# A change to a kernel

A Trainium2 kernel in raw Bass. Each change is traced through the code before it is run; then its result is given, and at the end why.

## The inputs

From the reference program:

~~~python
kernel_name = 'mk_conv_preact_d4_conv_nchw128_r4_88e4a0'
~~~

The reference program's inputs, by name, type and shape:

~~~text
x: float32 [16, 32, 32, 32]
L0_conv_router_w: float32 [128, 8]
L0_conv_w1: float32 [8, 128, 512]
L0_conv_w2: float32 [8, 256, 128]
L1_conv_w_om: float32 [27, 32, 3, 3]
L1_conv_b_om: float32 [27]
L1_conv_w: float32 [32, 32, 3, 3]
L1_conv_b: float32 [32]
L1_conv_gamma: float32 [32]
L1_conv_beta: float32 [32]
L1_conv_bn_mean: float32 [32]
L1_conv_bn_var: float32 [32]
L2_conv_W_enc: float32 [32, 256]
L2_conv_b_enc: float32 [256]
L2_conv_log_dt: float32 [256]
L2_conv_A_log_real: float32 [256, 4]
L2_conv_A_imag: float32 [256, 4]
L2_conv_C_real: float32 [256, 4]
L2_conv_C_imag: float32 [256, 4]
L2_conv_D: float32 [256]
L2_conv_W_glu: float32 [256, 512]
L2_conv_b_glu: float32 [512]
L2_conv_ln_gamma: float32 [256]
L2_conv_ln_beta: float32 [256]
L2_conv_W_dec: float32 [256, 32]
L2_conv_b_dec: float32 [32]
L3_conv_dw_w: float32 [32, 1, 7, 7]
L3_conv_dw_b: float32 [32]
L3_conv_ln_g: float32 [32]
L3_conv_ln_b: float32 [32]
L3_conv_w1: float32 [128, 32]
L3_conv_b1: float32 [128]
L3_conv_w2: float32 [32, 128]
L3_conv_b2: float32 [32]
L3_conv_ls: float32 [32]
~~~

## The kernel

This version passes the check below. Parts that the changes do not touch are left out, as marked.

~~~python
from contextlib import ExitStack
import numpy as np
import concourse.bass as bass
from concourse import mybir
B, C, H, W = 16, 32, 32, 32
P = 128
GI = P // C
NS = B // GI
HW = H * W
HALF = 512
EPS = 1e-5
PT = 2
NE = 8
HID = 256
TOK = (H // PT) * (W // PT)
D0 = C * PT * PT
# ... lines 17 to 25 left out
NT = HW // P
# ... lines 27 to 32 left out
JJ = 4
# ... lines 34 to 37 left out
GROUPS = (((0, 1), (2, 3)),) * 3 + (((0, 1), (2,), (3,)),)
# ... lines 39 to 42 left out
def sums(s):
    bunches = {0: ((0,), (1,), (2, 3)), NS - 1: GROUPS[NS - 1]}.get(s, ((0, 1), (2, 3)))
    return [(images, n) for images in bunches for n in range(2)]
def summed(s, m):
    return sum(len(sums(i)) for i in range(s)) + m
def tiles(s):
    return [(g, n * NJ + j, m) for m, (images, n) in enumerate(sums(s)) for j in range(NJ) for g in images]
TILES = [tiles(s) for s in range(NS)]
def last_tile(s, m):
    return max(t for t, tile in enumerate(TILES[s]) if tile[2] == m)
def place_in(s, m, g):
    images = sums(s)[m][0]
    return images.index(g) if len(images) > 1 else m % 2
def used(a, u):
    return sum(len(units(i)) // PAIR * (PAIR - 1) for i in range(a)) + u // PAIR * (PAIR - 1) + u % PAIR + 1
def pieces(a):
    return ((0, 2), (2, NJ), (NJ, NT)) if a == 0 else ((0, NJ), (NJ, NT))
# ... lines 60 to 64 left out
FOLDED = NS - 1
PARTS = FOLDED + len(GROUPS[NS - 1])
FINAL = (NS - 1, len(GROUPS[NS - 1]) - 1)
# ... lines 68 to 71 left out
def width(s):
    return HALF if s < FOLDED else frows(s) * W
def folded_in(s):
    return sum(folds(i) for i in range(FOLDED, s + 1))
def group_of(s):
    return min(s, FOLDED)
def halves(s):
    return range(2) if s < FOLDED else range(1)
def images_of(s):
    return ALL if s < FOLDED else GROUPS[FOLDED][s - FOLDED]
def nth(s, n):
    return 2 * min(s, FOLDED) + max(s - FOLDED, 0) + n
PE_TAPS = (3, 3, 11, 0, 16, 24)
READY = max(PE_TAPS[FOLDED:])
# ... lines 86 to 94 left out
    at, out = 0, {}
# ... lines 96 to 106 left out
CONSTS, NCONST = columns([
    ("ident", P), ("image_row", GI * KK), ("mean32", P), ("mean256", C),
# ... lines 109 to 118 left out
class Banks:
# ... lines 120 to 122 left out
        for name, bank in plan:
# ... lines 124 to 133 left out
    def read(self, eng, *name):
        b, k = self.where[name]
        eng.wait_ge(self.free[b], FROM + k + 1)
# ... lines 137 to 143 left out
    def wait(self, n=None):
# ... lines 145 to 183 left out
        self.at = {}
    def next(self, banks):
        k = self.at.get(banks, 0)
        self.at[banks] = k + 1
        return banks[k % len(banks)]
def bank_plan():
    plan, turns = [], Turns()
    for step in range(-1, NS + 1):
        alone = step <= 0
        third = (5, 6, 7) if step < NS - 1 else (5, 6, 7, 0, 1, 2)
        def use(banks, *names):
            plan.extend((name, turns.next(banks)) for name in names)
        for kind, *k in order(step):
# ... lines 197 to 200 left out
            elif kind == "l0_gates":
                use(small, ("turned", k[0]))
            elif kind == "l0_unit":
# ... lines 204 to 208 left out
            elif kind == "s4d":
                use(head, *(("turned_k", i) for i in range(3)))
            elif kind == "decoder":
                use(head, ("colmean",), ("constant",))
            elif kind == "l1_conv":
                use(head, *(("omc", k[0], n) for n in k[1]))
            elif kind == "l1_om":
                use(head, *(("om", k[0], n) for n in k[1]))
            elif kind == "l1_table":
                use(head, ("table", *k))
            elif kind == "turn":
                use((3,), ("sampled", *k))
            elif kind == "dcn":
                use((3,), ("dcn", *k))
            elif kind == "l2_y":
                use(third, ("y", *k))
            elif kind == "l2_g":
                use(third, ("gb", *k), ("ga", *k))
            elif kind == "l2_z":
                use(third, ("z", *k))
            elif kind == "l2_close":
                use(third, *((x, *k) for x in ("mu", "sq", "dec")))
            elif kind == "l3_head" and PE_TAPS[k[0]]:
                use(third if k[0] <= FOLDED else (4,) if k[0] < PARTS - 1 else (3,), *(("tap", k[0], n) for n in halves(k[0])))
            elif kind == "l3_sum":
                use(third, *(("mu3", k[0], n) for n in halves(k[0])))
            elif kind == "l3_center":
                use(third, *(("sq3", k[0], n) for n in halves(k[0])))
            elif kind == "l3_mlp":
# ... lines 238 to 242 left out
def head_a(a):
    parts = [("l1_norm", a)]
    if a == 0:
        parts += [("l1_rows", a)]
        for n in range(len(pieces(a))):
            parts += [(kind, a, (n,)) for kind in ("l1_conv", "l1_om", "l1_index", "l1_share")]
        return parts
    if a < SPLIT:
        parts += [("l1_conv", a, (0,)), ("l1_table", a, 0), ("l1_table", a, 1), ("l1_om", a, (0,)), ("l1_index", a, (0,))]
        parts += [("l1_table", a, t) for t in range(2, TPARTS)]
        parts += [("l1_share", a, (0,)), ("l1_conv", a, (1,)), ("l1_om", a, (1,)), ("l1_index", a, (1,))]
        return parts + [("l1_share", a, (1,))]
    parts += [("l1_conv", a, (0, 1)), ("l1_table", a, 0), ("l1_om", a, (0, 1)), ("l1_table", a, 1)]
    parts += [("l1_index", a, (0, 1)), ("l1_table", a, 2), ("l1_share", a, (0, 1))]
    return parts + [("l1_table", a, t) for t in range(3, TPARTS)]
def order_b(s):
    parts = []
    for t in range(NT * GI + 1):
        if t:
            parts.append((t, "turn", s, t - 1))
            m = TILES[s][t - 1][2]
            if t - 1 == last_tile(s, m):
                parts.append((t, "dcn", s, m))
        if t < NT * GI:
# ... lines 267 to 270 left out
    parts, due = [("l2_y", s, cs[0], d) for d in range(NB2)], []
# ... lines 272 to 281 left out
def order_l3(s):
    parts = [("l3_head", s)]
# ... lines 284 to 291 left out
    return parts + [(kind, s, n) for n in halves(s) for kind in ("l3_mlp", "l3_add")]
WEIGHT = dict(l2_y=3.5, l2_g=3.5, l2_z=1, l2_close=3, l0_unit=2.6, tap=1.4, pe_tap=1, l3_sum=4, l3_center=4, l3_scale=3,
              l3_mlp=6, l1_conv=8)
def spread(parts, places):
    out, parts = [], list(parts)
    for lo, hi, n in places:
        some, parts = parts[:n], parts[n:]
        total, at = sum(WEIGHT.get(x[0], 1) for x in some), 0
# ... lines 300 to 303 left out
    assert not parts
    return out
def heads(s):
    return [("l0_head", s), ("l0_spread", s), ("l0_route", s)]
def laid(step):
    g = PL.__getitem__
    last = NS - 1
    parts = order_b(step)
    def put(more, *places):
        nonlocal parts
        parts += spread(more, places if len(places) > 1 else [(*places[0], len(more))])
    if step == 0:
        put(units_a(1), (0, g("u1")))
        put([("l0_collect", 1), ("l0_shares", 2)], (g("u1"), g("u1") + .2))
        put([("l0_tail", 1)] + head_a(1), (g("t1"), g("h1")))
        put(units_a(2), (g("u2"), g("c2")))
        put([("l0_collect", 2)], (g("c2"), g("c2") + .1))
        put([("l0_tail", 2)] + head_a(2), (g("t2"), g("h2")))
        put([("decoder",)], (g("h2") + .1, g("h2") + .2))
        put(heads(1), (max(g("r3"), g("h2") + .2), max(g("u3"), g("h2") + .7)))
        put(units_a(3), (max(g("u3"), g("h2") + .7), g("c30")))
    if step in (1, 2):
        a = last_pass(step + 1)
        put(units_a(a), (max(0, g("route2") - 31.8), max(g("ub"), g("route2") - 31), 4), (g("ub"), g("uc"), 7), (g("uc"), g("c3"), len(units_a(a)) - 11))
    if step < last:
        a = last_pass(step + 1)
        o = "" if step else "0"
        put([("l0_collect", a)], (g("c3" if step else "c30") + .1, g("c3" if step else "c30") + .2))
        put([("l0_tail", a)] + head_a(a), (g("tail" + o), g("tail" + o) + .3, 2), (g("tail" + o) + .9, g("headend" + o), len(head_a(a)) - 1))
    if step < last - 1:
        at = max(g("route"), g("headend" + o) + .1)
        put(heads(step + 2), (at, at + .1, 1), (at + .1, at + .2, 1), (max(g("route2"), at + .3), max(g("route2"), at + .3) + .1, 1))
    def layer3(s, lo, hi):
        put(order_l3(s), (lo, lo + .5, 1), (lo + .5, hi - 2.5, K7 * K7), (hi - 2, hi + .8, 7))
    z = "z" if step == last else ""
    if step:
        free = max(0, (g("a0end") if step == 1 else g("aend")) - 31.6)
        put([("l2_head", step - 1, 1)], (max(g("bhead"), free), max(g("bhead"), free) + .1))
        put(sum(order_l2(step - 1, 1, 2), []), (max(g(z + "bstart"), free + .5), g(z + "bend")))
        layer3(step - 1, g(z + "bend"), g(z + "cend"))
    z = z if step else "0"
    h, lo, hi = ("a0head", "a0start", "a0end") if step == 0 else (z + "ahead", z + "astart", z + "aend")
    put([("l2_head", step, 0)], (g(h), g(h) + .1))
    put(sum(order_l2(step, 0, 1), []), (g(lo), g(hi)))
    if step == last:
        put([("l2_head", last, 1)], (g("zchead"), g("zchead") + .1))
        put(order_l3(FOLDED)[:g("cut")], (g("zaend") + 1, 32))
        put(sum(order_l2(last, 1, 2), []), (g("zcstart"), g("zcstop")))
    return [(step * NT * GI + t, *x) for t, *x in parts]
ENTIRE = []
def order(step):
    g = PL.__getitem__
# ... lines 356 to 363 stand in the diff
        return [x[1:] for x in ENTIRE if step * NT * GI <= x[0] < (step + 1) * NT * GI]
    end = NS * NT * GI
    third, fourth = order_l3(FOLDED), order_l3(FOLDED + 1)
    taps, ends = third[g("cut"):-5], third[-5:]
    some = [(-.9, "l2_head", last, 2)] + spread(taps, [(-.5, g("b1"), len(taps))])
    some += [(g("e3") + i * g("d3"), *x) for i, x in enumerate(ends)]
    taps, ends = fourth[1:-5], fourth[-5:]
    some += [(g("c0"), *fourth[0])] + spread(taps, [(g("c1"), g("c2"), len(taps))])
    some += [(g("e4") + i * g("d4"), *x) for i, x in enumerate(ends)]
    fifth = order_l3(PARTS - 1)
    taps, ends = fifth[1:-5], fifth[-5:]
    some += [(g("f0"), *fifth[0])] + spread(taps, [(g("f1"), g("f2"), len(taps))])
    some += [(g("f3") + i * g("d5"), *x) for i, x in enumerate(ends)]
    second = sum(order_l2(last, 2, 3), [])
    some += spread(second, [(0, g("last2"), len(second))])
    some = [x for x in ENTIRE if x[0] >= end] + [(end + 1 + x[0], *x[1:]) for x in some]
    return [x[1:] for x in sorted(some, key=lambda x: x[0])]
def build(nc, x, w1, w2, w_enc, params, consts, weights, places, out):
    x_v = x.rearrange("(s b) c h w -> (b c) s (h w)", s=NS)
    out_v = out.rearrange("(s b) c h w -> (b c) s (h w)", s=NS)
    table = nc.dram_tensor("corner_table", (2 * GI * TROWS, 2 * C), F32, kind="Internal").ap()
    corners = table
    gates = nc.dram_tensor("gate_of_token", (8 * NE, P), F32, kind="Internal").ap()
    with ExitStack() as ctx:
        def sb(name, shape, dt=F32):
            return ctx.enter_context(nc.sbuf_tensor(name, shape, dt))
        def sem(name):
            return ctx.enter_context(nc.semaphore(name))
        psum = [ctx.enter_context(nc.psum_tensor(f"bank{b}", [P, HALF], F32)) for b in range(8)]
        full = [sem(f"bank{b}_full") for b in range(8)]
        free = [sem(f"bank{b}_free") for b in range(8)]
        B0 = B1 = B2 = Banks(full, free, bank_plan())
        par = sb("par", [P, NPARAM])
        cst = sb("cst", [P, NCONST])
        wts = sb("wts", [P, NWEIGHT])
        w1_sb = sb("w1_sb", [P, NE, 4, P])
        w2_sb = sb("w2_sb", [P, NE, 2, P])
        wenc = sb("wenc", [P, DM])
        def prm(name):
            a, b = PARAMS[name]
            return par[:, a:b]
        def con(name):
            a, b = CONSTS[name]
            return cst[:, a:b]
        def wt(name):
            a, b = WEIGHTS[name]
            return wts[:, a:b]
        ident = con("ident")
        w_om = wt("w_om").rearrange("p (k m) -> p k m", k=KK)
        w_dcn = wt("w_dcn").rearrange("p (b m) -> p b m", b=3)
        w_glu = wt("w_glu").rearrange("p (k m) -> p k m", k=NB2)
        w1_3 = wt("w1_3").rearrange("p (g m) -> p g m", g=GI)
        X = sb("X", [P, NS, HW])
# ... lines 417 to 434 left out
        patches = xn0[:, :].rearrange("p (a b n) -> p a b n", a=PT, b=PT)
        xpad = sb("xpad", [P, PADLEN])
        bb = sb("bb", [P, NT, OMC])
        NK = GI * KK
        NXY = 2 * NK
        cw = [sb(f"cw{i}", [P, NT, NK, 4]) for i in range(2)]
        oms = [t[:, :, :, :].rearrange("p t k a -> p (t k a)")[:, 0:NT * OMC].rearrange("p (t m) -> p t m", t=NT)
# ... lines 442 to 450 left out
        fl = sb("fl", [P, NT, 2 * NK])
        fi = fl[:, :, :].bitcast(I32)
        fr = sb("fr", [P, NT, 2 * NK])
        mk, mk1 = (xg[:, i, 0:NT * NK].rearrange("p (t k) -> p t k", t=NT) for i in range(2))
        idx = [sb(f"idx{i}", [P, NT, NK], U32) for i in range(2)]
# ... lines 456 to 471 left out
        wk = sb("wk", [P, JJ, NB2, P])
# ... lines 473 to 477 left out
        def xn2(s):
            return xn2s[1 if s == NS - 1 else 0]
# ... lines 480 to 491 left out
        at = 2 * nv + NB2 * LM * C
# ... lines 493 to 515 left out
        at = READY * P + (H // GI + K7 - 1) * PW3
# ... lines 517 to 525 left out
        def ya_(s):
            return ya if s < FOLDED else ya_f[s - FOLDED]
        def yc_(s, n):
            return yc[:, n * HALF:(n + 1) * HALF] if s < FOLDED else yc_f[:, 0:width(s)] if s < PARTS - 1 else yc_l
        def ysq_(s, n):
            return ysq[:, n * HALF:(n + 1) * HALF] if s < FOLDED else ysq_f[:, 0:width(s)] if s < PARTS - 1 else ysq_l
        def hg_(s):
            return (hg_f if FOLDED <= s < PARTS - 1 else hg)[:, :, 0:width(s)]
        def t3_(s, n):
            return t3[n][:, :] if s < FOLDED else ya_f[s - FOLDED][:, 1]
        def diag_(s, t):
            if s >= FOLDED:
# ... lines 538 to 543 left out
        def window(s, t, n=None):
            if s >= FOLDED:
                return (xp3_fv, xp3_mv, xp3_lv)[s - FOLDED][:, t // K7:t // K7 + frows(s), t % K7:t % K7 + W]
            y0, rows_ = (0, H) if n is None else (n * (H // 2), H // 2)
            return xp3_v[:, y0 + t // K7:y0 + t // K7 + rows_, t % K7:t % K7 + W]
        names = """x0_in x_in par_in wts_in w_in0 w_in1 table_zero zeros_set exp_done a_inv eps_set s1_std
            s4_done wg_done k_there dec_there
            var_ready0 var_ready1 var_ready2 var_ready3 std_ready0 std_ready1 std_ready2 std_ready3
            xn0_ready xp_in o_in max_ready exp_ready gate_ready gate_out patch_ready he_used
# ... lines 553 to 556 left out
            shift_ready u_there shift3_ready strips_set strip_there ready_set""".split()
        S = {n: sem(n) for n in names}
# ... lines 559 to 561 left out
        x_fold_in = [sem(f"x_fold_in{i}") for i in range(PARTS - FOLDED)]
# ... lines 563 to 573 left out
        def span(a, halves):
            images = PASSES[a][1]
            lo, hi = pieces(a)[halves[0]][0], pieces(a)[halves[-1]][1]
            return halves[0], slice(lo, hi), slice(images[0] * KK, (images[-1] + 1) * KK)
        def summed_up(eng, s, n):
            if PE_TAPS[s]:
                B2.read(eng, "tap", s, n)
            else:
                eng.wait_ge(S["y3_ready"], sum(len(halves(i)) for i in range(s) if not PE_TAPS[i]) + n + 1)
# ... lines 583 to 589 left out
        def spread_patches(eng, s, images):
            for dy in range(PT):
                eng.wait_ge(S["xn0_ready"], s * PT + dy + 1)
                for dx in range(PT):
                    for g in images:
                        at = (dy * PT + dx) * C
                        eng.dma_start(xp[at:at + C, g], patches[g * C:(g + 1) * C, dy, dx]).then_inc(S["xp_in"], 16)
        def collect_patches(eng, a, images, halves_):
            for i in range(len(bunches(a))):
                B0.read(eng, "out", a, i)
            for g in images:
                i = [i for i, bunch in enumerate(bunches(a)) if g in bunch][0]
                k = (g - bunches(a)[i][0]) * TOK
                for dy in halves_:
                    for dx in range(PT):
                        at = (dy * PT + dx) * C
                        eng.dma_start(patches[g * C:(g + 1) * C, dy, dx], oT[i][at:at + C, k:k + TOK])\
                           .then_inc(S["o_in"], 16)
        def run(eng, parts, end=None):
            for step in range(-1, NS + 1):
# ... lines 610 to 615 left out
        def _(sp):
            sp.dma_start(X[:, 0], x_v[:, 0]).then_inc(S["x0_in"], 16)
            sp.dma_start(par[:, :], params).then_inc(S["par_in"], 16)
            sp.dma_start(cst[:, :], consts).then_inc(S["par_in"], 16)
# ... lines 620 to 623 left out
            def loads():
# ... lines 625 to 627 left out
                sp.dma_start(X[:, 1:NS], x_v[:, 1:NS]).then_inc(S["x_in"], 16)
# ... lines 629 to 639 left out
            def l0_gates(a):
                B0.read(sp, "turned", a)
# ... lines 642 to 644 left out
                sp.dma_start(gates, turned(a)).then_inc(S["gate_out"], 16)
# ... lines 646 to 648 left out
                sp.wait_ge(S["gate_out"], 16 * (a - SPLIT + 2 if a else 1))
                l0_shares(a)
            def l0_shares(a):
# ... lines 652 to 664 left out
            def l0_collect(a):
                collect_patches(sp, a, PASSES[a][1], range(PT) if a else (0,))
            def l1_rows(a):
# ... lines 668 to 672 left out
            def l1_table(a, t):
                s, images = PASSES[a]
                if a < SPLIT:
                    B0.read(sp, "table", a, t)
# ... lines 677 to 681 left out
                if t == 0 and s > 1:
                    sp.wait_ge(S["smp_ready"], FROM + (s - 1) * NT * GI)
                B0.read(sp, "table", a, t)
                for q in tiles_of(t):
                    sp.dma_start(tables[s % 2, q], tb[:, t % TRING, q % 2]).then_inc(table_out[t % TRING], 16)
            def l2_head(s, i):
# ... lines 688 to 692 left out
                for g in GROUPS[s][i]:
                    for j in range(JJ):
                        sp.dma_start(u4[j * C:(j + 1) * C, g, LM + j:LM + j + HW],
                                     xn2(s)[g * C:(g + 1) * C, :]).then_inc(u_in[g], 16)
            def l3_head(s):
                if s < FOLDED:
# ... lines 699 to 701 left out
                if s < PARTS - 1:
                    sp.wait_ge(S["xp3_ready"], s + 1)
                else:
                    sp.wait_ge(S["x2_added"], FROM + closed(NS, 0))
                for n in range(folds(s) if s < PARTS - 1 else 0):
                    at = n * frows(s) * PW3
                    to = (xp3_f, xp3_m)[s - FOLDED][n * many:(n + 1) * many, 0:(frows(s) + K7 - 1) * PW3]
                    sp.dma_start(to, xp3[r, at:at + (frows(s) + K7 - 1) * PW3]).then_inc(S["fold_in"], 16)
                for n in range(folds(s)):
                    sp.dma_start(x_f[s - FOLDED][n * many:(n + 1) * many], X[r, FOLDED, n * width(s):(n + 1) * width(s)])\
                      .then_inc(x_fold_in[s - FOLDED], 16)
            def l3_add(s, n):
                sp.wait_ge(S["x3_ready"], nth(s, n) + 1)
                if s >= FOLDED:
                    many = P // folds(s)
                    for i in range(folds(s)):
                        sp.dma_start(out_v[rows(images_of(s)), FOLDED, i * width(s):(i + 1) * width(s)],
                                     x_f[s - FOLDED][i * many:(i + 1) * many]).then_inc(S["out_done"], 16)
# ... lines 720 to 722 left out
            run(sp, dict(l0_spread=l0_spread, l0_gates=l0_gates, l0_shares=l0_shares, l0_unit=l0_unit, l0_collect=l0_collect, l1_rows=l1_rows, l1_table=l1_table, l2_head=l2_head, l3_head=l3_head, l3_add=l3_add))
            sp.wait_ge(S["out_done"], 16 * (2 * FOLDED + folded_in(PARTS - 1)))
        @block.gpsimd
        def _(pool):
# ... lines 727 to 766 left out
            for _ in range(6):
# ... lines 768 to 829 left out
            def sample(s, t):
# ... lines 831 to 837 left out
                elif t == 0:
# ... lines 839 to 847 left out
                if s or t >= GRING:
                    pool.wait_ge(S["smp_ready"], FROM + s * NT * GI + t - GRING + 1)
# ... lines 850 to 855 left out
            pool.wait_ge(S["smp_ready"], FROM + NS * NT * GI)
            pool.memset(xp3_l, 0.0).then_inc(S["strips_set"], 1)
            for i in range(READY):
                t = K7 * K7 - READY + i
                pool.tensor_scalar(ready[:, i], ident, prm("dw")[:, t:t + 1], None, ALU.mult).then_inc(S["ready_set"], 1)
        @block.scalar
        def _(act):
# ... lines 863 to 878 left out
            act.activation(std[:, 0:1], prm("l1_var"), ACT.Sqrt, bias=epst[:, :]).then_inc(S["s1_std"], 1)
            def s4d():
# ... lines 881 to 901 left out
            def l0_unit(a, u):
# ... lines 903 to 910 left out
                elif u >= 2:
                    act.wait_ge(S["he_used"], used(a, u - 2))
                elif a and u == 0:
# ... lines 914 to 919 left out
            def l0_collect(a):
                l0_result(a, len(bunches(a)) - 1)
                if a == 0:
                    collect_patches(act, a, PASSES[a][1], range(1, PT))
            def l1_conv(a, halves):
                for n in halves:
# ... lines 926 to 945 left out
            def l1_index(a, halves):
                h, ts_, ks = span(a, halves)
# ... lines 948 to 950 left out
            def turn(s, t):
                g, j, m = TILES[s][t]
                B1.filled(act, "sampled", s, t)
                if t == 0 and s:
                    B1.filled(act, "dcn", s - 1, len(sums(s - 1)) - 1)
                elif m and j % NJ == 0:
                    B1.filled(act, "dcn", s, m - 1)
                act.activation(st[:, place_in(s, m, g), :, j % NJ * P:(j % NJ + 1) * P],
                               psum[3][:, 0:3 * P].rearrange("p (k n) -> p k n", k=3), ACT.Copy).then_inc(free[3], 1)
            def dcn(s, m):
                r = rows(sums(s)[m][0])
                b = B1.bank("dcn", s, m)
                B1.filled(act, "dcn", s, m)
                act.activation(psum[b][r, :], psum[b][r, :], ACT.Relu, bias=bi1[r, :], scale=sc1[r, :])\
                   .then_inc(S["relu_done"], 1)
            def l2_head(s, i):
                root(2, heads_done(s, i) + 1, GROUPS[s][i])
                if (s, i) == FINAL:
# ... lines 969 to 972 left out
                    for j in range(2, JJ):
                        act.activation(u4[j * C:(j + 1) * C, g, LM + j:LM + j + HW], X[r, s], ACT.Identity,
                                       bias=shift[r, 0:1], scale=rs[r, 2:3]).then_inc(S["u_there"], 1)
            def l3_head(s):
                root(3, s + 1, images_of(s))
                if s == PARTS - 1:
# ... lines 979 to 981 left out
                    for n in range(2, GI):
                        to, have = strip_of(n)
                        act.activation(to, X[r, FOLDED].rearrange("p (h w) -> p h w", w=W)[:, have], ACT.Identity,
# ... lines 985 to 992 left out
            def l2_g(s, c, d):
                if c:
                    B2.read(act, "z", s, c - 1, d)
# ... lines 996 to 1003 left out
            def l2_z(s, c, d):
                B2.read(act, "z", s, c, d)
                if c >= GI:
                    B2.filled(act, "sq", s, close_of(s, c - GI))
                elif s:
# ... lines 1009 to 1016 left out
            def l2_end(s, q):
                r = both(s, q)
                B2.read(act, "sq", s, q)
# ... lines 1020 to 1022 left out
            def pe_tap(s, t):
                if s >= FOLDED:
# ... lines 1025 to 1030 left out
                act.activation(diag_(s, t), ident, ACT.Copy, scale=prm("dw")[:, t:t + 1])\
                   .then_inc(S["diag_ready"], 1)
            def l3_center(s):
                for n in halves(s):
                    B2.read(act, "mu3", s, n)
                    act.activation(ysq_(s, n), yc_(s, n), ACT.Square).then_inc(S["ysq_ready"], 1)
                for n in halves(s):
# ... lines 1038 to 1040 left out
                for n in halves(s):
                    B2.read(act, "sq3", s, n)
                    act.activation(ysq_(s, n), ysq_(s, n), ACT.Exp, scale=-0.5).then_inc(S["rstd3_ready"], 1)
            def l3_scale(s):
                for n in halves(s):
# ... lines 1046 to 1061 left out
            run(act, dict(s4d=s4d, l0_head=lambda s: root(0, s + 1), l0_spread=l0_spread, l0_route=l0_route,
                          l0_unit=l0_unit, l0_collect=l0_collect, l1_norm=lambda a: root(1, a + 1, PASSES[a][1]), l1_conv=l1_conv, l1_table=l1_table,
                          l1_index=l1_index, turn=turn, dcn=dcn, l2_head=l2_head, l2_y=l2_y, l2_g=l2_g, l2_z=l2_z,
# ... lines 1065 to 1067 left out
        def _(dve):
# ... lines 1069 to 1081 left out
            dve.wait_ge(S["s1_std"], 1)
# ... lines 1083 to 1090 left out
            def decoder():
# ... lines 1092 to 1105 left out
                B0.read(dve, "colmean")
                B0.read(dve, "constant")
            def load_conv():
                dve.wait_ge(S["wts_in"], 48)
                dve.wait_ge(S["x_in"], 16)
                ch.did(tt(bb[:, :, :], bb[:, :, :], prm("b_om").unsqueeze(1).to_broadcast([P, NT, OMC]), ALU.add))
# ... lines 1112 to 1121 left out
            def l0_head(s):
                mean, r = norm(s, 0, s + 1)
                grid = X[:, s].rearrange("p (h a w b) -> p a b h w", h=H // PT, a=PT, b=PT)
                for dy in range(PT):
                    ts(patches[:, dy].rearrange("p b (h w) -> p b h w", h=H // PT), grid[:, dy], mean, r,
                       ALU.subtract, ALU.mult).then_inc(S["xn0_ready"], 1)
            def l0_route(s):
# ... lines 1129 to 1134 left out
                B0.read(dve, "router", s)
# ... lines 1136 to 1167 left out
            def l0_unit(a, u):
# ... lines 1169 to 1173 left out
                B0.read(dve, "gate", a, u)
# ... lines 1175 to 1178 left out
            def l0_tail(a):
                s, images = PASSES[a]
                r = rows(images)
                xv = X[r, s].rearrange("p (h a w b) -> p h a b w", a=PT, b=PT, w=W // PT)
                dve.wait_ge(S["o_in"], sum(len(PASSES[i][1]) for i in range(a + 1)) * PT * PT * 16)
                for dy in range(PT):
                    xd = xv[:, :, dy].rearrange("p h b w -> p b h w")
                    ch.did(tt(xd, xd, patches[r, dy].rearrange("p b (h w) -> p b h w", h=H // PT), ALU.add))
# ... lines 1187 to 1198 left out
            def l1_rows(a):
# ... lines 1200 to 1206 left out
            def l1_om(a, halves):
                h, tt_, ks = span(a, halves)
                for n in halves:
# ... lines 1210 to 1214 left out
                for n in halves:
                    B0.read(dve, "om", a, n)
                pos = own(a, om(a)[:, tt_, 0:NXY], 2)
                ts(pos, pos, 0.0, float(H + 1), ALU.max, ALU.min).then_inc(S["om_ready"], 1)
            def l1_index(a, halves):
                h, at, ks = span(a, halves)
# ... lines 1221 to 1238 left out
            def l1_share(a, halves):
                h, at, ks = span(a, halves)
# ... lines 1241 to 1251 left out
            def sample(s, t):
                g, j, m = TILES[s][t]
                i = t % GRING
                dve.wait_ge(gathered[i], (s * (NT * GI // GRING) + t // GRING + 1) * 16 * KK)
                rows = gt[:, i].rearrange("p k a c -> p (k a) c")
                images, n = sums(s)[m]
# ... lines 1258 to 1262 left out
                at = (j % NJ * len(images) + images.index(g)) * KK * 4
# ... lines 1264 to 1268 left out
                if t >= 2:
                    B1.filled(dve, "sampled", s, t - 2)
                elif s:
                    B1.filled(dve, "sampled", s - 1, NT * GI + t - 2)
                tt(sm[:, t % 2, 0:KK * C].rearrange("p (k c) -> p k c", k=KK), gt[:, i, :, 0], gt[:, i, :, 1],
                   ALU.add).then_inc(S["smp_ready"], 1)
            def dcn(s, m):
                images, n = sums(s)[m]
# ... lines 1277 to 1279 left out
                b = B1.bank("dcn", s, m)
                tt(xh, xh, psum[b][r, :], ALU.add).then_inc(free[b], 1)
            def l2_head(s, i):
                r = rows(GROUPS[s][i])
                images = GROUPS[s][i]
                n = max(m for m, (some, half) in enumerate(sums(s)) if some[-1] <= images[-1])
                B1.read(dve, "dcn", s, n)
                mean, rstd = norm(s, 2, heads_done(s, i) + 1, images)
                if (s, i) == FINAL:
# ... lines 1289 to 1291 left out
                    for j in range(2):
                        ts(u4[j * C:(j + 1) * C, g, LM + j:LM + j + HW], X[r, s], mean, rstd, ALU.subtract, ALU.mult)\
                            .then_inc(S["u_there"], 1)
                    return
                if s < NS - 1:
                    if s or i:
                        B2.filled(dve, "sq", *((s, i - 1) if i else (s - 1, len(GROUPS[s - 1]) - 1)))
                    for g in images if s else ():
                        dve.wait_ge(u_in[g], FROM + s * 16 * JJ)
                ts(xn2(s)[r, :], X[r, s], mean, rstd, ALU.subtract, ALU.mult).then_inc(S["u_ready"], 1)
            def l2_g(s, c, d):
                B2.read(dve, "ga", s, c, d)
                stt(out=tg[:, d], in0=tg[:, d], scalar=1.0, in1=ae[:, d], op0=ALU.add, op1=ALU.mult)\
                    .then_inc(S["glu_done"], 1)
            def l2_z(s, c, d):
# ... lines 1307 to 1311 left out
                elif s:
# ... lines 1313 to 1318 left out
            def l2_var(s, q):
# ... lines 1320 to 1322 left out
                B2.read(dve, "mu", s, q)
                tt(var2[r, :], psum[b][r, :], musq[r, :], ALU.subtract).then_inc(free[b], 1)
            def l2_end(s, q):
# ... lines 1326 to 1334 left out
                B2.read(dve, "dec", s, q)
                stt(out=x1, in0=var2[r, :], scalar=dconst[r, 0:1], in1=x1, op0=ALU.add, op1=ALU.add)\
                    .then_inc(S["x2_added"], 1)
            def l3_head(s):
                r, at = rows(images_of(s)), group_of(s)
                dve.wait_ge(S["x2_added"], FROM + (closed(s + 1, 0) if s < FOLDED else closed(at, s - FOLDED + 1)))
                mean, rstd = norm(at, 3, s + 1, images_of(s))
                if s == PARTS - 1:
# ... lines 1343 to 1353 left out
            def tap(s, t):
# ... lines 1355 to 1358 left out
                if t == 0:
                    if s < FOLDED:
                        dve.wait_ge(S["xp3_ready"], s + 1)
                    elif s < PARTS - 1:
# ... lines 1363 to 1366 left out
                elif t == 1:
                    op = ts(y, win, weight, None, ALU.mult)
                else:
                    if last[a]:
                        ch.wait(last[a])
                    op = stt(out=y, in0=win, scalar=weight, in1=y, op0=ALU.mult, op1=ALU.add)
                last[a] = ch.did(op)
            def l3_sum(s):
                y = ya_(s)
                ch.wait()
                if not PE_TAPS[s]:
                    for n in halves(s):
                        h = slice(n * width(s), (n + 1) * width(s))
                        tt(y[:, 0, h], y[:, 0, h], y[:, 1, h], ALU.add).then_inc(S["y3_ready"], 1)
                    return
                ch.then(tt(y[:, 0], y[:, 0], y[:, 1], ALU.add))
                for n in halves(s):
                    h = slice(n * width(s), (n + 1) * width(s))
                    B2.filled(dve, "tap", s, n)
                    b = B2.bank("tap", s, n)
                    tt(y[:, 0, h], y[:, 0, h], psum[b][:, 0:width(s)], ALU.add).then_inc(free[b], 1)
            def l3_center(s):
                for n in halves(s):
                    h = slice(n * width(s), (n + 1) * width(s))
                    B2.filled(dve, "mu3", s, n)
                    summed_up(dve, s, n)
                    b = B2.bank("mu3", s, n)
                    tt(yc_(s, n), ya_(s)[:, 0, h], psum[b][:, 0:width(s)], ALU.subtract).then_inc(free[b], 1)
            def l3_scale(s):
                for n in halves(s):
                    dve.wait_ge(S["rstd3_ready"], nth(s, n) + 1)
                    B2.read(dve, "mu3", s, n)
                    tt(yc_(s, n), yc_(s, n), ysq_(s, n), ALU.mult).then_inc(S["yz_ready"], 1)
            def l3_add(s, n):
                B2.read(dve, "mlp", s, n)
                if s < FOLDED:
                    xh = X[:, s, n * HALF:(n + 1) * HALF]
                else:
                    xh = x_f[s - FOLDED]
                    dve.wait_ge(x_fold_in[s - FOLDED], 16 * folds(s))
                tt(xh, xh, t3_(s, n), ALU.add).then_inc(S["x3_ready"], 1)
            def restart():
                ch.restart()
                last[:] = 0, 0
            run(dve, dict(load_conv=load_conv, decoder=decoder, l0_head=l0_head, l0_route=l0_route,
                          l0_gates=l0_gates, l0_gated=l0_gated, l0_unit=l0_unit, l0_tail=l0_tail, l1_norm=l1_norm, l1_rows=l1_rows, l1_om=l1_om, l1_index=l1_index, l1_share=l1_share,
                          sample=sample, dcn=dcn, l2_head=l2_head, l2_g=l2_g, l2_z=l2_z, l2_var=l2_var,
                          l2_end=l2_end, l3_head=l3_head, tap=tap, l3_sum=l3_sum, l3_center=l3_center,
                          l3_scale=l3_scale, l3_add=l3_add), end=restart)
        @block.tensor
        def _(pe):
            mm = pe.matmul
# ... lines 1419 to 1424 stand in the diff
                w_dec = wt("w_dec").rearrange("p (d c) -> p d c", d=NB2)
                pe.wait_ge(S["wg_done"], 1)
                b = B0.bank("colmean")
                B0.vacant(pe, "colmean")
                for d in range(NB2):
                    op = mm(psum[b][:, 0:C], con("mean256")[:, 0:1].to_broadcast([P, P]), wg2[:, d], start=d == 0,
                            stop=d == NB2 - 1)
                op.then_inc(full[b], 1)
                b = B0.bank("constant")
                B0.vacant(pe, "constant")
                for d in range(NB2):
                    for g in range(GI):
                        op = mm(psum[b][g * C:(g + 1) * C, 0:1], w_dec[:, d], prm("ln2_b")[:, d:d + 1], start=d == 0,
                                stop=d == NB2 - 1)
                op.then_inc(full[b], 1)
            def s4d():
                pe.wait_ge(S["s4_done"], 1)
                for t in range(JJ):
                    b = B0.bank("turned_k", t // 2)
                    if t % 2 == 0:
                        B0.vacant(pe, "turned_k", t // 2)
                    for d in range(NB2):
                        op = pe.transpose(psum[b][:, (t % 2 * NB2 + d) * P:(t % 2 * NB2 + d + 1) * P],
                                          kw[:, d, t * JJ:(t + 1) * JJ].rearrange("p j s -> p (j s)"), ident)
                    if t % 2:
                        op.then_inc(full[b], 1)
                b = B0.bank("turned_k", 2)
                B0.vacant(pe, "turned_k", 2)
                for d in range(NB2):
# ... lines 1454 to 1465 stand in the diff
                B0.vacant(pe, "turned", a)
                pe.transpose(psum[b][0:8 * NE, 0:P], gate[:, :, :].rearrange("p t e -> p (t e)"), ident)\
                  .then_inc(full[b], 1)
            def l0_h(a, u):
                images, e, h = units(a)[u]
                w = len(images) * TOK
                if a == 0 and u in (0, NE):
                    pe.wait_ge(S[f"w_in{u // NE}"], 32)
# ... lines 1474 to 1479 stand in the diff
                mm(psum[b][:, 0:w], w1_sb[:, e, h], xg[:, u // 2 % 2, 0:w], start=True, stop=True).then_inc(full[b], 1)
            def l0_out(a, u):
                images, e, h = units(a)[u]
                w = len(images) * TOK
                B0.read(pe, "value", a, u)
                first, last = u % PAIR == 0, u % PAIR == PAIR - 1
                if first:
                    B0.vacant(pe, "out", a, u // PAIR)
                mm(psum[2][:, 0:w], w2_sb[:, e, h], he[:, u % 2, 0:w], start=first, stop=last)\
                    .then_inc(full[2] if last else S["he_used"], 1)
            def l1_table(a, t):
                pe.wait_ge(S["xpad_ready"], a + 1)
                B0.vacant(pe, "table", a, t)
                b = B0.bank("table", a, t)
                for side in range(2):
                    for q in tiles_of(t):
                        at, to = q * P + side * PW, (side * 2 + q % 2) * P
# ... lines 1497 to 1502 stand in the diff
                    b = B0.bank("omc", a, n)
                    lo, hi = pieces(a)[n]
                    for k in range(KK):
                        y0, y1 = lo * (P // W) + k // 3, hi * (P // W) + k // 3
                        op = mm(psum[b][0:OMC, 0:(hi - lo) * P], w_om[:, k],
                                xpad_v[:, y0:y1, k % 3:k % 3 + W], start=k == 0, stop=k == KK - 1)
                    op.then_inc(full[b], 1)
            def l1_om(a, halves):
                for n in halves:
                    B0.read(pe, "omc", a, n)
                    B0.vacant(pe, "om", a, n)
                    b = B0.bank("om", a, n)
                    lo, hi = pieces(a)[n]
                    for t in range(hi - lo):
                        at = (lo + t) * P
                        op = pe.transpose(psum[b][:, t * OMC:(t + 1) * OMC], omt[0:OMC, at:at + P],
                                          ident[0:OMC, 0:OMC])
                    op.then_inc(full[b], 1)
            def turn(s, t):
                pe.wait_ge(S["smp_ready"], FROM + s * NT * GI + t + 1)
                B1.vacant(pe, "sampled", s, t)
# ... lines 1524 to 1529 stand in the diff
                images, n = sums(s)[m]
                for t in range(last_tile(s, m) - len(images) + 1, last_tile(s, m) + 1):
                    B1.read(pe, "sampled", s, t)
                for k in range(3):
                    for g in images:
# ... lines 1535 to 1540 stand in the diff
                    pe.wait_ge(S["u_there"], JJ)
                elif n == 0:
                    pe.wait_ge(u_in[g], FROM + (s + 1) * 16 * JJ)
                B2.vacant(pe, "y", s, c, d)
                b = B2.bank("y", s, c, d)
                for t in range(JJ):
                    at = LM + n * HALF - JJ * t
                    op = mm(psum[b][:, :], wk[:, t, d], u4[:, g, at:at + HALF], start=t == 0,
                            stop=t == JJ - 1 and n > 0)
                if n == 0:
                    op = mm(psum[b][:, 0:LM], corr[:, d], ident[0:LM, 0:LM], start=False, stop=True)
                op.then_inc(full[b], 1)
            def l2_g(s, c, d):
                B2.read(pe, "y", s, c, NB2 - 1)
                B2.read(pe, "y", s, c, 0)
                for kind, col in (("gb", DM), ("ga", 0)):
                    name = (kind, s, c, d)
                    B2.vacant(pe, *name)
                    for k in range(NB2):
                        op = mm(psum[B2.bank(*name)][:, :], w_glu[:, k, col + d * P:col + (d + 1) * P],
                                yg[:, c % 2, k], start=k == 0, stop=k == NB2 - 1)
                    op.then_inc(full[B2.bank(*name)], 1)
            def l2_z(s, c, d):
                n, g = unit(s, c)
                b = B2.bank("z", s, c, d)
                B2.vacant(pe, "z", s, c, d)
                r, at = slice(d * C, (d + 1) * C), LM + d + n * HALF
                mm(psum[b][:, :], wenc[r, d * P:(d + 1) * P], u4[r, g, at:at + HALF], start=True, stop=True)\
                    .then_inc(full[b], 1)
            def l2_close(s, q):
                cs = closing(s, q)
                pe.wait_ge(S["sq_ready"], (s * 8 + cs[-1] + 1) * NB2)
                B2.read(pe, "z", s, cs[-1], NB2 - 1)
                for kind, weight, src in (("mu", None, rb), ("sq", None, sqb), ("dec", wdp, rb)):
                    b = B2.bank(kind, s, q)
                    B2.vacant(pe, kind, s, q)
                    for d in range(NB2):
                        for c in cs:
                            g = strip(s, c)
                            lhs = weight[:, d] if weight is not None else con("mean256")[:, 0:C]
                            op = mm(psum[b][g * C:(g + 1) * C, :], lhs, src[:, slot(s, c), d], start=d == 0,
                                    stop=d == NB2 - 1)
                    op.then_inc(full[b], 1)
            def pe_tap(s, t):
                many = PE_TAPS[s]
                i = t - (K7 * K7 - many)
                if i == 0:
                    if s < FOLDED:
                        pe.wait_ge(S["xp3_ready"], s + 1)
                    elif s < PARTS - 1:
                        pe.wait_ge(S["fold_in"], 16 * folded_in(s))
                    else:
                        pe.wait_ge(S["strip_there"], GI)
                    for n in halves(s):
                        B2.vacant(pe, "tap", s, n)
                if s < FOLDED:
                    pe.wait_ge(S["diag_ready"], sum(PE_TAPS[:s]) + i + 1)
                else:
                    pe.wait_ge(S["ready_set"], t - (K7 * K7 - READY) + 1)
                for n in halves(s):
                    op = mm(psum[B2.bank("tap", s, n)][:, 0:width(s)], diag_(s, t), window(s, t, n),
                            start=i == 0, stop=i == many - 1)
                    if i == many - 1:
                        op.then_inc(full[B2.bank("tap", s, n)], 1)
# ... lines 1605 to 1610 stand in the diff
                    B2.vacant(pe, "mu3", s, n)
# ... lines 1612 to 1629 stand in the diff
                    B2.read(pe, "hid", s, n, g)
                for g in range(GI):
                    op = mm(psum[b][g * C:(g + 1) * C, 0:width(s)], wt("w2_3"), hg_(s)[:, g], start=True, stop=True)
                op.then_inc(full[b], 1)
            def l0_unit(a, u):
                if u < len(units(a)):
                    l0_h(a, u)
                if u:
                    l0_out(a, u - 1)
            run(pe, dict(load_conv=load_conv, s4d=s4d, decoder=decoder, l0_route=l0_route,
                         l0_gates=l0_gates, l0_unit=l0_unit, l1_conv=l1_conv, l1_om=l1_om, l1_table=l1_table, turn=turn, dcn=dcn,
                         l2_y=l2_y, l2_g=l2_g, l2_z=l2_z, l2_close=l2_close, pe_tap=pe_tap, l3_sum=l3_sum,
                         l3_center=l3_center, l3_mlp=l3_mlp))
def shape_constants():
    c = np.zeros((P, NCONST), np.float32)
    def put(name, a):
        lo, hi = CONSTS[name]
        c[:, lo:hi] = a.reshape(P, hi - lo)
    put("ident", np.eye(P, dtype=np.float32))
    put("image_row", np.broadcast_to(np.repeat(np.arange(GI) * TROWS, KK).astype(np.float32), (P, GI * KK)))
    put("mean32", np.kron(np.eye(GI), np.full((C, C), 1.0 / C)).astype(np.float32))
    put("mean256", np.full((P, C), 1.0 / DM, np.float32))
    put("rank", np.broadcast_to(np.arange(NE, 0, -1).astype(np.float32), (P, NE)))
    return c
def tap_places():
    base = np.zeros((P, NT, 3, GI, KK), np.float32)
    p, t, k = np.arange(P)[:, None, None], np.arange(NT)[None, :, None], np.arange(KK)[None, None, :]
    base[:, :, 0] = (t * (P // W) + p // W + k // 3)[:, :, None]
    base[:, :, 1] = (p % W + k % 3 + 0 * t)[:, :, None]
    return base.reshape(P, NT * OMC)
def lay_out(a):
    f = {n: np.asarray(v) for n, v in a.items()}
    L0, L1, L2, L3 = (f"L{i}_conv_" for i in range(4))
    def patch(w, axis):
        w = np.moveaxis(w, axis, 0)
        w = w.reshape((C, PT, PT) + w.shape[1:])
        w = np.moveaxis(w, 0, 2)
        return np.moveaxis(w.reshape((D0,) + w.shape[3:]), 0, axis)
    w1 = patch(f[L0 + "w1"], 1).transpose(1, 0, 2).reshape(P, NE * 4 * P)
    w2 = patch(f[L0 + "w2"], 2).reshape(NE, 2, P, D0).transpose(2, 0, 1, 3).reshape(P, NE * 2 * P)
    params = np.zeros((P, NPARAM), np.float32)
    def put(name, v):
        lo, hi = PARAMS[name]
        params[:, lo:hi] = v.reshape(P, hi - lo)
    def by_image(v):
        return np.concatenate([v.reshape(C, -1)] * GI, axis=0)
    def by_state(v):
        return v.reshape(NB2, P, -1).transpose(1, 0, 2)
    for name, src in (("l1_b", L1 + "b"), ("l1_gamma", L1 + "gamma"), ("l1_beta", L1 + "beta"),
                      ("l1_mean", L1 + "bn_mean"), ("l1_var", L1 + "bn_var"), ("b_dec", L2 + "b_dec"),
                      ("dw_b", L3 + "dw_b"), ("ln3_g", L3 + "ln_g"), ("ln3_b", L3 + "ln_b"),
                      ("b2", L3 + "b2"), ("ls", L3 + "ls"), ("dw", L3 + "dw_w")):
        put(name, by_image(f[src]))
# ... lines 1683 to 1729 left out
~~~

## The check

Each version is built for the chip and then run in the instruction-level simulator with its race detector on. The run must end, and the outputs must be finite and agree with the reference within bounds. A version can fail by a data race, a semaphore race, a deadlock, NaN or inf, wrong values, a read of memory that it has not written, or a refusal by the build. The simulator fills memory that was never written with NaN and refuses most reads of bytes that still belong to an earlier tile.

## Change 1, to the kernel above

~~~diff
--- before.py
+++ after.py
@@ -356,8 +356,8 @@
     last = NS - 1
     if step < 0:
         parts = heads(0) + units_a(0) + [("load_conv",), ("l0_collect", 0), ("l0_tail", 0)] + head_a(0)
-        at = parts.index(("l1_rows", 0))
-        return parts[:at] + [("s4d",), parts[at], ("l0_shares", 1)] + parts[at + 1:]
+        at, later = parts.index(("l1_rows", 0)), parts.index(("l1_conv", 0, (1,)))
+        return parts[:at + 1] + [("l0_shares", 1)] + parts[at + 1:later] + [("s4d",)] + parts[later:]
     if not ENTIRE:
         ENTIRE.extend(sorted(sum((laid(s) for s in range(NS)), []), key=lambda x: x[0]))
     if step < NS:
@@ -1419,6 +1419,9 @@
             for started in full + free + [S["diag_used"]]:
                 pe.sem_inc(started, FROM)
             pe.wait_ge(S["par_in"], 32)
+            def keep(bank, n):
+                for _ in range(n):
+                    mm(psum[bank][:, 0:P], ident, ident, start=True, stop=True)
             def load_conv():
                 pe.wait_ge(S["wts_in"], 48)
             def decoder():
@@ -1454,12 +1457,19 @@
                     op = pe.transpose(psum[b][0:LM, d * P:(d + 1) * P], cor[:, d], ident)
                 op.then_inc(full[b], 1)
             def l0_route(s):
+                if s == 0:
+                    pe.wait_ge(S["s1_std"], 1)
+                    keep(3, 9)
+                    pe.wait_ge(S["xn0_ready"], 1)
+                    keep(3, 22)
                 pe.wait_ge(S["xp_in"], (s + 1) * GI * PT * PT * 16)
                 B0.vacant(pe, "router", s)
                 for t in range(8):
                     op = mm(psum[2][:, t * NE:(t + 1) * NE], xp[:, t // 2, t % 2 * P:(t % 2 + 1) * P],
                             prm("router"), start=True, stop=True)
                 op.then_inc(full[2], 1)
+                if s == 0:
+                    keep(3, 16)
             def l0_gates(a):
                 b = B0.bank("turned", a)
                 pe.wait_ge(S["gate_ready"], PASSES[a][0] + 1)
@@ -1474,6 +1484,10 @@
                 b = B0.bank("gate", a, u)
                 B0.vacant(pe, "gate", a, u)
                 mm(psum[b][:, 0:w], w1_sb[:, e, 2 + h], tokens(xpf, images), start=True, stop=True).then_inc(full[b], 1)
+                if (a, u) == (0, 0):
+                    keep(3, 6)
+                    pe.wait_ge(S["gate_out"], 16)
+                    keep(3, 10)
                 b = B0.bank("value", a, u)
                 pe.wait_ge(S["patch_ready"], shares_done(a, u // 2) + 1)
                 B0.vacant(pe, "value", a, u)
@@ -1497,6 +1511,10 @@
                         op = pe.transpose(psum[b][:, to:to + P], xpad[:, at:at + P], ident)
                 op.then_inc(full[b], 1)
             def l1_conv(a, halves):
+                if (a, halves) == (0, (0,)):
+                    keep(3, 28)
+                    pe.wait_ge(S["std_ready1"], 1)
+                    keep(3, 3)
                 pe.wait_ge(S["xpad_ready"], a + 1)
                 for n in halves:
                     B0.vacant(pe, "omc", a, n)
@@ -1524,6 +1542,8 @@
                 for k in range(3):
                     op = pe.transpose(psum[3][:, k * P:(k + 1) * P], sm[:, t % 2, k * P:(k + 1) * P], ident)
                 op.then_inc(full[3], 1)
+                if (s, t) == (NS - 1, NT * GI - 1):
+                    keep(4, 12)
             def dcn(s, m):
                 B1.vacant(pe, "dcn", s, m)
                 b = B1.bank("dcn", s, m)
@@ -1535,6 +1555,9 @@
                         op = mm(psum[b][g * C:(g + 1) * C, :], w_dcn[:, k], st[:, place_in(s, m, g), k], start=k == 0,
                                 stop=k == 2)
                 op.then_inc(full[b], 1)
+                if (s, m) == (NS - 1, len(sums(s)) - 1):
+                    B1.read(pe, "dcn", s, m)
+                    keep(3, 22)
             def l2_y(s, c, d):
                 n, g = unit(s, c)
                 if n == 0 and (s, g) == (FINAL[0], GROUPS[FINAL[0]][FINAL[1]][0]):
@@ -1605,6 +1628,8 @@
                 if i < many - 1 and s < FOLDED:
                     op.then_inc(S["diag_used"], 1)
             def l3_sum(s):
+                if FOLDED <= s < PARTS - 1:
+                    keep(3, 6)
                 for n in halves(s):
                     summed_up(pe, s, n)
                     b = B2.bank("mu3", s, n)
@@ -1612,18 +1637,26 @@
                     mm(psum[b][:, 0:width(s)], con("mean32"), ya_(s)[:, 0, n * width(s):(n + 1) * width(s)], start=True, stop=True)\
                         .then_inc(full[b], 1)
             def l3_center(s):
+                if s == FOLDED:
+                    keep(3, 7)
+                elif s == PARTS - 1:
+                    keep(4, 2)
                 for n in halves(s):
                     pe.wait_ge(S["ysq_ready"], nth(s, n) + 1)
                     b = B2.bank("sq3", s, n)
                     B2.vacant(pe, "sq3", s, n)
                     mm(psum[b][:, 0:width(s)], con("mean32"), ysq_(s, n), start=True, stop=True).then_inc(full[b], 1)
             def l3_mlp(s, n):
+                if s == PARTS - 1:
+                    keep(4, 14)
                 pe.wait_ge(S["yn_ready"], nth(s, n) + 1)
                 for g in range(GI):
                     b = B2.bank("hid", s, n, g)
                     B2.vacant(pe, "hid", s, n, g)
                     r = slice(g * C, (g + 1) * C)
                     mm(psum[b][:, 0:width(s)], w1_3[r, g], yc_(s, n)[r, :], start=True, stop=True).then_inc(full[b], 1)
+                if s >= FOLDED:
+                    keep(3 if s == FOLDED else 4, 9 if s == FOLDED else 5)
                 b = B2.bank("mlp", s, n)
                 B2.vacant(pe, "mlp", s, n)
                 for g in range(GI - 3, GI):
~~~

### Trace

1. Diff by hunk.
 - `order(-1)`: `("s4d",)` moves from before `l1_rows` to before `("l1_conv", 0, (1,))`. This affects the `turned_k` turns on the head banks.
 - `keep(bank, n)`: n matmuls `ident` x `ident` into `psum[bank][:, 0:P]`, start and stop set, no increment.
 - `l0_route(0)`: waits on `s1_std` and `xn0_ready`, keeps 9, 22 and 16 on bank 3.
 - `l0_h(0,0)`: 6 on bank 3, a wait `gate_out` 16, 10 more.
 - `l1_conv(0,(0,))`: 28 on bank 3, a wait `std_ready1` 1, 3 more.
 - `turn(3,31)`: 12 on bank 4.
 - last `dcn`: `B1.read`, 22 on bank 3.
 - `l3_sum` for s=3,4: 6 on bank 3.
 - `l3_center`: s=3 bank 3 (7), s=5 bank 4 (2).
 - `l3_mlp`: s=5 bank 4 (14) first; then s=3 bank 3 (9), s=4,5 bank 4 (5).

2. Operands of `keep`. `ident` is [128,128] fp32 in `cst`. The output is 128 fp32 columns, 512 B, inside one 2 KiB bank. `cst` arrives by a DMA on `par_in`, and PE has `pe.wait_ge(S["par_in"], 32)` before any handler. Legal and initialised. With start set, each such matmul clears the written bits of the whole bank on all four quadrants, per the Trainium skill's PSUM page. Columns 128 to 511 keep their data, but an open accumulation group in that bank would lose its sum. So both unread data and open groups matter.

3. Constants. NS=4, FOLDED=3, GROUPS[3] has three groups, so PARTS=6. `PE_TAPS` = (3,3,11,0,16,24). Part 4 taps use `(4,)`, part 5 taps use `(3,)`, and part 3 has none. `turn` and `dcn` use `(3,)`. `third` holds 5,6,7 and, from step 3, also 0,1,2, never 3 or 4. The tuples `small` and `head` stand in lines left out.

4. Does the list splice lose or repeat a part? Before: `parts[:at]`, s4d, l1_rows, l0_shares 1, rest. After: `parts[:at+1]` ends in l1_rows, then l0_shares 1, then `parts[at+1:later]`, s4d, `parts[later:]`. `pieces(0)` has three entries, so `("l1_conv", 0, (1,))` exists and lies after l1_rows. Each part occurs once.

5. Does the bank plan follow? `bank_plan` iterates over `order(step)`, and PE `s4d` takes its banks from `B0.bank("turned_k", ...)`; conv and om do too. The turns of `turned_k` and of conv and om of piece 0 shift, and `vacant` and `read` look them up in the same plan. Engines run the same list, so a shared order remains.

6. Who needs `s4d` early? Its result feeds `wk` and `corr`, first read in `l2_y` in step 0, still later. Could `kw` or `cor` share bytes with something that pieces 0 of `l1_om`, `l1_index` or `l1_share` write, now ahead of it? Their declarations are left out, as are the ACT lines of `s4d`. The printed `mk` view on `xg` shows that aliasing is used in this kernel. Nothing printed shows such an overlap here; it stays an open risk.

7. The waits in `l0_route(0)`. `s1_std` is raised once by ACT in its preamble (`ACT.Sqrt ... .then_inc(S["s1_std"], 1)`). `xn0_ready` is raised by DVE in `l0_head(0)`, ahead of `l0_route` in the order. The existing `xp_in` wait already needs the patches, which need `xn0_ready`. DVE itself waits `s1_std` before its parts, so neither wait adds a cycle. Both semaphores are raised by one engine each.

8. `gate_out` at `l0_h(0,0)`. Could it block for ever? SP writes `gates` in `l0_gates(0)` after `B0.read(sp, "turned", 0)`, whose PE transpose precedes unit 0. The next old wait, `patch_ready`, depends on shares taken after SP's own `gate_out` wait, so the new wait asks for nothing later. Could two DMAs fill the 16? SP waits for 16 in the a=0 case before going on, so the later gate DMA starts after the first landed. Ordered.

9. `std_ready1` before the first conv: `l1_norm(0)` stands first in `head_a(0)`, and ACT runs `root(1, a + 1, ...)` there. `xpad_ready` asked next needs the normalised rows anyway. No cycle.

10. Bank 3 in step -1. No `turn` or `dcn` has run, so no sampled data is there. If `head` contained bank 3 in the lone steps, would keep(3, 31) at the first conv hurt? With s4d moved behind it, no printed head user stands earlier in step -1, so nothing unread would be in it. At `l0_h(0,0)` the gate result is unread; only a `small` containing 3 would break it, and that tuple is not printed. The router is in `psum[2]` and `out` in `psum[2]`, both apart from 3. The first `turn(0,0)` comes later on the same PE queue, whose matmuls complete in program order.

11. `turn(3,31)` with bank 4. Tables and convs of the last pass may have used bank 4 through head. Are their readers ordered before this write? PE waited `smp_ready` for sample 31 of step 3. That sum follows the gathers, which follow the table DMAs, which follow the ACT table copies; DVE's own om reads are earlier on its queue, and ACT's omc copies are waited for by `B0.read(pe, "omc", ...)`. Part 4 taps are placed at `end + 1 + c1`, beyond this turn for any non-negative c1. Closed for the printed users.

12. Last `dcn`. m is the last of TILES[3], at t=32 of the step. ACT applies ReLU in place, then DVE adds with `.then_inc(free[b], 1)`. `B1.read(pe, "dcn", s, m)` waits for exactly that, so the 22 matmuls come after both readers. Might DVE or ACT need a later PE part first? Their `dcn` handlers stand in the same place of the common list and need `full[3]`, already attached to `op`. No cycle. `turn(3,31)` itself keeps on 4, not 3, so the three transposed blocks stay intact for ACT.

13. Tail on bank 3. `l3_sum(3)`, `l3_center(3)` and `l3_mlp(3)` keep on 3, after the last dcn provided e3 lies in the tail (`end + 1 + e3`). The other user is the part 5 tap group, open for 24 taps and unread until DVE's `l3_sum(5)`. `l3_sum(4)` also keeps on 3. Does it stand before the first part 5 tap? That needs e4 < f1 or so; the values are in `PL`, left out. Part 5 taps need `strip_there`, which follows the last `x2_added`, so they are late. From `l3_mlp(4)` on, the code turns to bank 4, consistent with taps 5 starting between.

14. Tail on bank 4. Its data is the part 4 taps, read by DVE in `l3_sum(4)` with `.then_inc(free[b], 1)`. PE's `l3_sum(4)` calls `summed_up`, which does `B2.read(eng, "tap", s, n)`. Then `l3_mlp(4)`, `l3_center(5)` and `l3_mlp(5)` come after it in the list. No `keep(4)` falls inside the taps of part 4: the s=3 calls use bank 3.

15. Full and free counts: `keep` increments nothing, so every `FROM + k` value stays valid. The extra `read` only waits.

16. Weighing. No printed line yields a fault. The riskiest new accesses are `keep(3, 22)` after the last dcn, closed by `B1.read`, and `keep(3, 6)` in `l3_sum(4)`, resting on unseen placements; the moved s4d rests on unseen aliases. The forecast is that the version passes, with wrong values the main alternative.

Verdict before the run: it passes the check (chance of passing: 77 in 100).

### Result

The version passed the check. It also gave the right result on a Trainium2 chip.

## Why change 1 passed

A near version failed with a semaphore race:

~~~text
SemaphoreRace: PE (I-10111) waits for semaphore $141 xp_in >= 16, which can be met by SP (I-62) (incremented it to 16) and also by Activation (I-4579) (incremented it to 96): on hardware the wait may pass after either.
~~~

From that version to this one:

~~~diff
--- before.py
+++ after.py
@@ -1422,5 +1422,5 @@
             def keep(bank, n):
                 for _ in range(n):
-                    mm(psum[bank][:, 0:2 * P], ident, cst[:, 0:2 * P], start=True, stop=True)
+                    mm(psum[bank][:, 0:P], ident, ident, start=True, stop=True)
             def load_conv():
                 pe.wait_ge(S["wts_in"], 48)
@@ -1460,8 +1460,7 @@
                 if s == 0:
                     pe.wait_ge(S["s1_std"], 1)
-                    keep(3, 15)
-                    for i in range(1, GI * PT * PT):
-                        pe.wait_ge(S["xp_in"], i * 16)
-                        keep(3, 1)
+                    keep(3, 9)
+                    pe.wait_ge(S["xn0_ready"], 1)
+                    keep(3, 22)
                 pe.wait_ge(S["xp_in"], (s + 1) * GI * PT * PT * 16)
                 B0.vacant(pe, "router", s)
@@ -1514,9 +1513,5 @@
             def l1_conv(a, halves):
                 if (a, halves) == (0, (0,)):
-                    keep(3, 13)
-                    for i in range(1, PT * PT + 1):
-                        pe.wait_ge(S["o_in"], i * 16)
-                        keep(3, 2)
-                    keep(3, 6)
+                    keep(3, 28)
                     pe.wait_ge(S["std_ready1"], 1)
                     keep(3, 3)
@@ -1563,12 +1558,8 @@
                 if (s, m) == (NS - 1, len(sums(s)) - 1):
                     B1.read(pe, "dcn", s, m)
-                    keep(3, 18)
+                    keep(3, 22)
             def l2_y(s, c, d):
                 n, g = unit(s, c)
                 if n == 0 and (s, g) == (FINAL[0], GROUPS[FINAL[0]][FINAL[1]][0]):
-                    if d == 0:
-                        for i in range(1, JJ):
-                            pe.wait_ge(S["u_there"], i)
-                            keep(3, 2)
                     pe.wait_ge(S["u_there"], JJ)
                 elif n == 0:
~~~

The easiest place to break was the set of new PE waits that pace `keep` in the first pass. A partial wait on a semaphore whose increments are all equal, as here, is safe only if every increment that it does not count is ordered after the wait or after the increments that it counts.

The near version waited inside a loop with `pe.wait_ge(S["xp_in"], i * 16)`. Its message says that `xp_in >= 16` can be met by SP and also by Activation, which raised it to 96. The helper `spread_patches` ends each `dma_start` with `.then_inc(S["xp_in"], 16)`, and both engines issue such DMAs, so a partial count does not say which patch landed. The message gives this rule. The Trainium skill's DMA page gives the ground on the chip: DMAs in flight together on one semaphore can fill each other's counts.

This version waits for `S["xn0_ready"], 1` instead. The printed increments of that name are DVE's, in order, in `l0_head`. The `xp_in` wait that remains, `(s + 1) * GI * PT * PT * 16`, is 256 for s = 0: 16 DMAs of 16, the full count.

The `o_in` loop (SP and ACT both collect for pass 0) and the `u_there` loop (DVE and ACT) had the same shape, so they were likely faults too, but the message does not name them. The last `keep(3, 22)` is held by `B1.read(pe, "dcn", s, m)`, after DVE's increment of `free[b]`.

The trace in hindsight. The forecast was right. Step 7 decided it: "Both semaphores are raised by one engine each", here in order by that engine's compute instructions, the property that the near version's `xp_in` loop lacked. Step 8 settled the same question for `gate_out`: SP waits for the first gate DMA before it starts the later one. Step 9 argued only against a cycle for `std_ready1` and did not ask who increments it; those lines are left out. Steps 6, 10, 11, 13 and 14 rested in part on left-out aliases, the `small` and `head` tuples or `PL` values. The pass settles those doubts for the simulator's checks, and the chip run gave a right result for that run.

To carry over. When a wait is added only to pace filler matmuls, list every engine whose DMAs or instructions increment that semaphore. With two unordered issuers of equal increments, only the full count identifies what has landed; a semaphore raised in order by one compute engine may be waited for at a partial value.
